# A change to a kernel

A Trainium2 kernel in raw Bass. Each change is traced through the code before it is run; then its result is given, and at the end why.

## The inputs

From the reference program:

~~~python
kernel_name = 'mk_hybrid_d2_jaxref_r4_50afb2'
~~~

The reference program's inputs, by name, type and shape:

~~~text
L0_attn_a_x: float32 [8, 1024, 256]
L0_attn_a_Wq: float32 [256, 256]
L0_attn_a_bq: float32 [256]
L0_attn_a_Wk: float32 [256, 256]
L0_attn_a_bk: float32 [256]
L0_attn_a_Wv: float32 [256, 256]
L0_attn_a_bv: float32 [256]
L0_attn_b_q_w: float32 [1024, 256]
L0_attn_b_k_w: float32 [256, 256]
L0_attn_b_v_w: float32 [256, 256]
L0_attn_b_o_w: float32 [256, 1024]
L0_attn_b_dw_r: float32 [256, 1, 7]
L0_attn_b_pw_r: float32 [256, 256]
L0_attn_b_dw_i: float32 [256, 1, 7]
L0_attn_b_pw_i: float32 [256, 256]
L0_attn_b_gate_w: float32 [256, 256]
L0_attn_b_alpha_raw: float32 [1]
L0_ffn_Wg: float32 [8, 256]
L0_ffn_W1: float32 [8, 256, 1024]
L0_ffn_b1: float32 [8, 1024]
L0_ffn_W2: float32 [8, 1024, 256]
L0_ffn_b2: float32 [8, 256]
L1_attn_a_Wq: float32 [256, 512]
L1_attn_a_Wk: float32 [256, 512]
L1_attn_a_Wv: float32 [256, 512]
L1_attn_a_Wo: float32 [512, 256]
L1_attn_b_Wqkv: float32 [768, 256]
L1_attn_b_bqkv: float32 [768]
L1_attn_b_Wout: float32 [256, 256]
L1_attn_b_bout: float32 [256]
L1_ffn_weight: float32 [256, 256]
L1_ffn_aux_weight1: float32 [256, 256]
L1_ffn_aux_weight2: float32 [256, 256]
L1_ffn_bias: float32 [256]
~~~

## The kernel

This version passes the check below. Parts that the changes do not touch are left out, as marked.

~~~python
from contextlib import ExitStack
import numpy as np
import concourse.bass as bass
from concourse import mybir
P = 128
F32 = mybir.dt.float32
BF16 = mybir.dt.bfloat16
F16 = mybir.dt.float16
F32R = mybir.dt.float32r
U32 = mybir.dt.uint32
I32 = mybir.dt.int32
ALU = mybir.AluOpType
ACT = mybir.ActivationFunctionType
AX_X = mybir.AxisListType.X
BATCH, SEQ, HID = 8, 1024, 256
HC = HID // P
TB = SEQ // P
NT = BATCH * TB
# ... lines 19 to 21 left out
def skewed(eng, count, phases, unroll=2):
    latest = max(delay for delay, _ in phases)
    def step(at, slot):
        for delay, run in phases:
            index = at - delay
            if isinstance(at, int) and not 0 <= index < count:
                continue
            run(index, (slot - delay) % unroll)
    first = latest + unroll
    first += -first % unroll
    blocks = (count - first) // unroll
    if blocks < 2:
        first, blocks = 0, 0
    for at in range(first):
        step(at, at % unroll)
    if blocks:
        with eng.Fori(first, first + (blocks - 1) * unroll + 1, unroll) as at:
            for u in range(unroll):
                step(at + u, u)
    for at in range(first + blocks * unroll, count + latest):
        step(at, at % unroll)
class Chain:
    def __init__(self, eng, sem):
        self.eng, self.sem, self.n = eng, sem, 0
    def then(self, ins):
        ins.then_inc(self.sem, 1)
        self.n += 1
        self.eng.wait_ge(self.sem, self.n)
def variances(nc, c, R, var_ready, tiles=slice(0, NT)):
    raw, mean, var, diff = R.raw[:, tiles], R.mean[:, tiles], R.var[:, tiles], R.diff[:, tiles]
    c.then(nc.vector.tensor_tensor(mean, raw[:, :, 1], raw[:, :, 4], ALU.add))
    c.then(nc.vector.tensor_tensor(diff, raw[:, :, 1], raw[:, :, 4], ALU.subtract))
    c.then(nc.vector.tensor_tensor(var, raw[:, :, 2], raw[:, :, 5], ALU.add))
    c.then(nc.vector.tensor_tensor(diff, diff, diff, ALU.mult))
    c.then(nc.vector.tensor_scalar(diff, diff, 0.25, EPS, ALU.mult, ALU.add))
    c.then(nc.vector.scalar_tensor_tensor(out=var, in0=var, scalar=1.0 / HID, in1=diff, op0=ALU.mult, op1=ALU.add))
    nc.vector.tensor_scalar(mean, mean, -0.5, None, ALU.mult).then_inc(var_ready, 1)
def scales(nc, c, R, tiles=slice(0, NT)):
    c.then(nc.vector.reciprocal(R.rstd[:, tiles], R.var[:, tiles]))
    c.then(nc.vector.tensor_tensor(R.shift[:, tiles], R.mean[:, tiles], R.rstd[:, tiles], ALU.mult))
def layernorm_scales(nc, dve, R, step, var_ready, std_ready, tiles=slice(0, NT)):
    c = Chain(dve, step)
    variances(nc, c, R, var_ready, tiles)
    dve.wait_ge(std_ready, 1)
    scales(nc, c, R, tiles)
    return c
def std_of_var(nc, act, R, var_ready, std_ready, tiles=slice(0, NT), count=1):
    act.wait_ge(var_ready, count)
    nc.scalar.activation(R.var[:, tiles], R.var[:, tiles], ACT.Sqrt).then_inc(std_ready, 1)
# ... lines 71 to 74 left out
class Stage:
    finished, cleared = [], []
    def __init__(self, nc, tag):
        self.nc, self.tag, self.ctx, self.sem_ctx, self.sems = nc, tag, ExitStack(), ExitStack(), []
    def __enter__(self):
        return self
    def sb(self, name, shape, dt=F32):
        return self.ctx.enter_context(self.nc.sbuf_tensor(f"{self.tag}_{name}", shape, dt))
    def ps(self, name, shape=(P, 512), dt=F32):
        return self.ctx.enter_context(self.nc.psum_tensor(f"{self.tag}_{name}", list(shape), dt))
    def sem(self, name):
        self.sems.append(self.sem_ctx.enter_context(self.nc.semaphore(f"{self.tag}_{name}")))
        return self.sems[-1]
    @staticmethod
    def clear_finished(eng):
        for sems, sem_ctx in Stage.finished:
# ... lines 91 to 101 left out
    def __init__(self, nc):
        self.stack, self.left = ExitStack(), ()
        self.block = self.stack.enter_context(nc.Block())
    def wait_left(self, eng):
        for s, count in self.left:
            eng.wait_ge(s, count)
def row_of(tensor, i):
    return tensor[:, bass.ds(i, 1), :].rearrange("p a b -> p (a b)")
def tanh_ffn(nc, R, tag, sem_, bias, out=None):
    sem = sem_
    RING, AHEAD = 4, 4
    with ExitStack() as ctx:
        def sb(name, shape, dt=F32):
            return ctx.enter_context(nc.sbuf_tensor(f"{tag}_{name}", shape, dt))
        def ps(name, shape, dt=F32):
            return ctx.enter_context(nc.psum_tensor(f"{tag}_{name}", shape, dt))
        split = out is not None
# ... lines 119 to 129 left out
        step, var_ready, std_ready = sem("step"), sem("var_ready"), sem("std_ready")
        stored = sem("stored")
        psT_ready, xT_ready, psY_ready = sem("psT_ready"), sem("xT_ready"), sem("psY_ready")
        pre_ready, th_ready, x_ready = sem("pre_ready"), sem("th_ready"), sem("x_ready")
        wc_high, wc_ready, xT_high = sem("wc_high"), sem("wc_ready"), sem("xT_high")
        with nc.Block() as block:
# ... lines 136 to 224 left out
            def _(pool):
                Stage.clear_finished(pool)
# ... lines 227 to 243 stand in the diff
        zero = sb("zero", [P, 1], U32)
        ban = [ps(f"bank{i}") for i in range(8)]
        q_loaded = [sem(f"q_loaded{q}") for q in range(QUARTERS)]
        def load_quarter(sp, e, q):
# ... lines 248 to 250 left out
            else:
                rows = slice((q - 2) * QF * P, (q - 1) * QF * P)
# ... lines 253 to 258 left out
        w_high, w_ready, b2_ready = sem("w_high"), sem("w_ready"), sem("b2_ready")
        HALF = SEQ // 2
        ROWS = BATCH * E
        RING = 16
        with Stage(nc, tag + "r") as rt:
            xn = rt.sb("xn", [P, RING, HID])
            L, Lx, Lsum = rt.sb("L", [P, NT, E]), rt.sb("Lx", [P, NT, E]), rt.sb("Lsum", [P, NT])
# ... lines 266 to 273 left out
                qkv, wo = rt.sb("qkv", [P, 3 * HC, HID]), rt.sb("wo", [P, HC, HID])
# ... lines 275 to 286 left out
            with nc.Block() as block:
# ... lines 288 to 362 left out
                def _(act):
                    std_of_var(nc, act, R, r_["var_ready"], r_["std_ready"])
                    act.wait_ge(r_["scaled"], 1)
                    def normalize(i):
                        if i >= RING:
                            act.wait_ge(stored[i // 4 % PARTS], 16 * (i // RING))
                        nc.scalar.activation(xn[:, i % RING], R.X[:, i, :], ACT.Identity, bias=R.shift[:, i:i + 1],
                                             scale=R.rstd[:, i:i + 1]).then_inc(r_["act_xn"], 1)
# ... lines 371 to 381 left out
                    for i in mine[early:split_at]:
# ... lines 383 to 389 stand in the diff
                            act.wait_ge(weights_turned, max(n + 1, 3))
                            to = flat[:, n * 4 * P:(n + 1) * 4 * P] if n < 3 else wo[:].rearrange("p c r -> p (c r)")
# ... lines 392 to 415 left out
                    nc.vector.memset(R.turnstile[:], 0.0).then_inc(r_["scaled"], 1)
# ... lines 417 to 459 left out
                def _(pool):
# ... lines 461 to 465 left out
                    def normalize(i):
                        if i >= RING:
                            pool.wait_ge(stored[i // 4 % PARTS], 16 * (i // RING))
                        nc.gpsimd.tensor_scalar(xn[:, i % RING], R.X[:, i, :], R.rstd[:, i:i + 1], R.shift[:, i:i + 1],
                                                ALU.mult, ALU.add).then_inc(r_["pool_xn"], 1)
                    mine = [i for i in range(NT) if shared_out(i)]
                    for i in mine[:12]:
                        normalize(i)
                    for q in range(QUARTERS):
# ... lines 475 to 481 stand in the diff
        gate_g = gate[:].rearrange("p e b -> p (e b)")
        index_g = index[:].rearrange("p e b -> p (e b)")
        with Stage(nc, tag + "e") as ex:
            U = 2 * PE_
            rows, y = R.rows, R.y
            ex_in, exT = ex.sb("ex_in", [P, 2, 2, HID]), ex.sb("exT", [P, 2, 2, HC, 2 * P], F32R)
# ... lines 488 to 491 left out
            bias = ex.sb("bias", [P, 2, NF])
# ... lines 493 to 496 left out
            rows_ready, x_turned, xT_ready, up_done, h_ready = (ex.sem("rows_ready"), ex.sem("x_turned"), ex.sem("xT_ready"),
                                                               ex.sem("up_done"), ex.sem("h_ready"))
            x_high, h_low = ex.sem("x_high"), ex.sem("h_low")
            PARTS = ((0, 0), (0, 1), (1, 0))
            down_done, pre_ready, y_ready, turns = (ex.sem("down_done"), ex.sem("pre_ready"), ex.sem("y_ready"),
                                                     [ex.sem("turns0"), ex.sem("turns1")])
            joined = Joined(nc)
            block = joined.block
            @block.sync
            def _(sp):
                with sp.Fori(1, E) as e:
# ... lines 508 to 513 stand in the diff
            def _(pool):
                def fetch(t, s):
                    pair = rows[:, s, :]
# ... lines 517 to 545 left out
            def _(pe):
# ... lines 547 to 555 left out
                def up(t, s):
                    par = s // PE_
                    pe.wait_ge(xT_ready, t + 1)
                    if s % PE_ == 0:
                        pe.wait_ge(w_ready, t + 2)
                    for f in range(NF):
                        bank = bh[f % 4]
                        if f >= 4 or past(t, 1):
# ... lines 564 to 570 stand in the diff
                    par = s // PE_
                    if s % PE_ == 0:
                        pe.wait_ge(w_ready, t + QUARTERS)
                    pe.wait_ge(h_low, NF * t + NF)
                    for u in range(2):
                        if past(t, 1):
                            pe.wait_ge(pre_ready, 2 * t - 1 + u)
# ... lines 578 to 584 stand in the diff
            @block.scalar
            def _(act):
                def split_w(t, s):
                    if isinstance(t, int) and t < QUARTERS:
                        return
                    q, par = s % QUARTERS, s // QUARTERS
                    loads = 2 if q == QUARTERS - 1 else 1
                    act.wait_ge(q_loaded[q], loads * (4 * (t - q) + 16))
                    if past(t, 2 * PE_):
                        if q < 2:
# ... lines 595 to 601 stand in the diff
                        act.wait_ge(bias_ready, t + PE_)
                    for f in range(NF):
                        act.wait_ge(up_done, NF * t + f + 1)
                        if f == 0 and past(t, 2):
                            act.wait_ge(down_done, t - 1)
                        if f % 2 == 0 and (f >= 4 or past(t, 1)):
                            act.wait_ge(h_low, NF * t + f - 2)
                        for to in (hT[:, s % 2, 0, f], h[:, f % 4]):
                            last = nc.scalar.activation(to, bh[f % 4][:, 0:2 * P], ACT.Gelu_apprx_tanh,
# ... lines 611 to 616 stand in the diff
                    q, par = s % QUARTERS, s // QUARTERS
                    if isinstance(t, int) and t < QUARTERS:
                        return
# ... lines 620 to 626 stand in the diff
                        if past(t, U):
                            dve.wait_ge(h_ready, NF * (t - PE_))
                        nc.vector.tensor_scalar(bias[:, s // PE_], b1[:, bass.ds(t * (NF // PE_), NF)], 0.0, None, ALU.add
                                                ).then_inc(bias_ready, PE_)
# ... lines 631 to 659 left out
                def stats(t, s):
                    if isinstance(t, int) and PAIRS - PE_ <= t < PAIRS - 2:
                        for b in (2 * (s % PE_), 2 * (s % PE_) + 1):
                            dve.wait_ge(R.row_back[b], 16 * (before + 1))
                            for j in range(TB):
# ... lines 665 to 674 stand in the diff
    BINS = (CH // 2 + 1 - LOW, CH // 2 - LOW)
    FROM = (LOW, CH // 2 + LOW)
    CB = SEQ // CH
    TAPS = 7
    HEADS, KV, HD, E = 16, 4, 64, 8
    PRS = HEADS // 2
    T = CB * LOW
    ON_PE = (HC - 1, 1)
    PAIRS = [(c, r) for c in range(HC) for r in range(2)]
# ... lines 684 to 689 left out
    with Stage(nc, "sp") as st:
        sb, ps, sem = st.sb, st.ps, st.sem
# ... lines 692 to 695 left out
        xn = sb("xn", [P, 4, HID])
# ... lines 697 to 715 left out
        H = part(16).rearrange("p (k d) -> p k d", k=G)
        xT = part(20).rearrange("p (k c t) -> p k c t", k=G, c=HC)
        bank = [ps(f"bank{i}") for i in range(8)]
# ... lines 719 to 721 left out
        for name, to in (("gate_w", gwT), ("q_w", qwT), ("k_w", None), ("v_w", vwT), ("pw_r", pwT[0]), ("pw_i", pwT[1]), ("o_w", owT)):
# ... lines 723 to 728 left out
        for n, (src, staged, to) in enumerate(jobs):
# ... lines 730 to 737 left out
        c_loaded, k_loaded, wg_loaded, alpha_loaded = sem("c_loaded"), sem("k_loaded"), sem("wg_loaded"), sem("alpha_loaded")
        step, var_ready, std_ready, scaled = sem("step"), sem("var_ready"), sem("std_ready"), sem("scaled")
        FIRST, REST = slice(0, NT // 2), slice(NT // 2, NT)
# ... lines 741 to 744 left out
        xn_ready, xp_ready, f_done, f_ready = (sem(n) for n in "xn_ready xp_ready f_done f_ready".split())
# ... lines 746 to 753 left out
        XT_done, xT_ready, L_done, L_copied, LT_done, L_ready = (sem(n) for n in "XT_done xT_ready L_done L_copied LT_done L_ready".split())
# ... lines 755 to 762 left out
        with joined.stack:
# ... lines 764 to 1018 left out
                def normalize(i):
                    if i >= 4:
                        act.wait_ge(f_done, i // 2 - 1)
                    nc.scalar.activation(xn[:, i % 4], R.X[:, i, :], ACT.Identity, scale=R.rstd[:, i:i + 1], bias=R.shift[:, i:i + 1]
                                         ).then_inc(xn_ready, 1)
# ... lines 1024 to 1241 left out
                def close(u):
                    s = u % STEPS
                    dve.wait_ge(gx_in[s], 16 * 4 * (u // STEPS + 1))
                    if u >= 1:
                        dve.wait_ge(Y_done, u)
                    for k in range(G):
                        dve.wait_ge(H_done, G * u + k + 1)
                        nc.vector.scalar_tensor_tensor(out=H[:, k], in0=gx[:, s, k], scalar=1.0, in1=yb[k][:, 0:HID],
                                                       op0=ALU.add, op1=ALU.mult).then_inc(H_ready, 1)
# ... lines 1251 to 1319 left out
            def _(pool):
# ... lines 1321 to 1331 left out
                for b in range(BATCH):
# ... lines 1333 to 1337 left out
                    for c in range(HC):
                        for k in range(G):
                            for r in range(2):
                                for t in range(STEPS):
                                    first = b % SLOTS * CB + 2 * (G * t + k)
# ... lines 1343 to 1363 stand in the diff
        QT, KT = sb("QT", [P, 2, UT, 2, P]), sb("KT", [P, 2, UT, 2, P])
        QTg, KTg = sb("QTg", [P, 2, UT, P]), sb("KTg", [P, 2, UT, P])
        V = sb("V", [P, 2, UT, P])
        KW, KQe = sb("KW", [P, 2, 2, P]), sb("KQe", [P, 2, 2, P])
        U, Ug = sb("U", [P, 2, P]), sb("Ug", [P, 2, P])
        WT, OT = sb("WT", [P, 2, P]), sb("OT", [P, 2, 2 * UT, P], F32R)
        O = sb("O", [P, UT, P])
        state = sb("state", [P, 2, UT, 3, DK])
# ... lines 1372 to 1385 stand in the diff
            return head_rows((h + 2) % HG)
        def tile(t):
            return t // UT
        def place(t):
            return tile(t) // 2 % 2, t % UT, tile(t) % 2
# ... lines 1391 to 1411 left out
        with joined.stack:
# ... lines 1413 to 1431 stand in the diff
                    pe.wait_ge(s_["KT_ready"], halves_to(tile(t)))
# ... lines 1433 to 1448 left out
                def turn_W(t):
                    pe.wait_ge(s_["WT_ready"], t + 1)
                    pe.wait_ge(s_["U_ready"], t + 1)
                    nc.tensor.transpose(bU[:, 3 * P:4 * P], WT[:, t % 2], R.ident[:]).then_inc(s_["W_turned"], 1)
                def turn_KQ(t):
                    at = place(t)
                    if t >= 1:
                        pe.wait_ge(s_["U_ready"], t)
# ... lines 1457 to 1468 stand in the diff
                        cols = slice((2 * half + k) * P, (2 * half + k + 1) * P)
                        for m, (a, b, c) in enumerate((a, b, c) for a, b in PARTS for c in range(HC)):
                            last = nc.tensor.matmul(bank[:, 2 * k * P:2 * (k + 1) * P], w[:, a, n, c, cols], xnT[:, b, c],
                                                    start=(m == 0), stop=(m == 2 * len(PARTS) - 1))
                    last.then_inc(s_[("QT_done", "KT_done")[n]], 1)
# ... lines 1474 to 1532 left out
                    pe.wait_ge(s_["V_ready"], tile(t) + 1)
# ... lines 1534 to 1546 left out
                def state_products(t):
                    for m, of in ((0, head_rows), (1, turned_rows)):
                        for h in range(HG):
                            nc.tensor.matmul(bX[head_rows(h), HID + m * DK:HID + (m + 1) * DK], KQe[:, t % 2, 0, head_rows(h)],
                                             KW[:, t % 2, m, of(h)], start=True, stop=True, tile_position=(0, h * DK))
                    for h in range(HG):
# ... lines 1553 to 1561 stand in the diff
                        pe.wait_ge(s_["w_ready"], n + 1)
                    project(n, half, bank)
                pe.wait_ge(s_["w_ready"], 4)
                for t in range(NU + 3):
# ... lines 1566 to 1611 left out
                        last.then_inc(s_["C_done"], 1)
                    if 1 <= t <= NU and updates(t - 1):
# ... lines 1614 to 1624 stand in the diff
                def copy_turned(n, half, p, bank):
                    to, done, ready = ((QT, "QT_done", "QT_ready"), (KT, "KT_done", "KT_ready"))[n]
# ... lines 1627 to 1629 left out
                    nc.scalar.copy(to[:, p % 2, 2 * half:2 * half + 2].rearrange("p u j t -> p (u j t)"), bank[:]).then_inc(s_[ready], 1)
# ... lines 1631 to 1656 left out
                def copy_KQ(t):
                    act.wait_ge(s_["turned"], t + 1)
                    if t >= 1:
                        act.wait_ge(s_["W_turned"], t)
                    nc.scalar.copy(KW[:, t % 2, 0], bU[:, P:2 * P]).then_inc(s_["K_ready"], 1)
# ... lines 1662 to 1675 stand in the diff
                        copy_WT(t - 1)
                    if 1 <= t <= NU:
# ... lines 1678 to 1686 left out
                    if 3 <= in_pair < 7 and p + 1 < NT // 2:
                        copy_turned(*divmod(in_pair - 3, 2), p + 1, bJ)
                    if t >= 2:
# ... lines 1690 to 1702 stand in the diff
                    nc.vector.tensor_tensor(low, bJ[:], high.bitcast(F32), ALU.subtract).then_inc(s_["xT_ready"], 1)
                def update(t):
                    dve.wait_ge(s_["S_done"], updates_to(t))
                    new = bX[:, HID:HID + 3 * DK].rearrange("p (m v) -> p m v", m=3)
                    old, to = state[:, tile(t) % 2, t % UT], state[:, (tile(t) + 1) % 2, t % UT]
                    if t >= UT:
                        dve.wait_ge(s_["C_done"], t - UT + 2)
                    if carries(t):
                        dve.wait_ge(s_["S_ready"], updates_to(t - UT))
                        ins = nc.vector.scalar_tensor_tensor(out=to, in0=old, scalar=DECAY, in1=new, op0=ALU.mult, op1=ALU.add)
                    else:
                        ins = nc.vector.tensor_copy(to, new)
                    ins.then_inc(s_["S_ready"], 1)
# ... lines 1716 to 1720 left out
                    nc.vector.tensor_copy(O[:, t % UT], bX[:, O_AT]).then_inc(s_["O_copied"], 1)
# ... lines 1722 to 1734 left out
                def residual(i):
                    dve.wait_ge(s_["out_done"], i + 1)
                    nc.vector.tensor_tensor(R.X[:, i, :], R.X[:, i, :], mixed(i)[:, 0:HID], ALU.add).then_inc(s_["x_ready"], 1)
# ... lines 1738 to 1747 stand in the diff
                    if 2 <= t < NU + 2 and updates(t - 2):
# ... lines 1749 to 1754 stand in the diff
                        ins = nc.vector.bn_stats(R.raw[:, late, :], R.X[:, late, :])
                        if late == NT - 1:
                            c.then(ins)
# ... lines 1758 to 1764 stand in the diff
                        if mixed(m) is bX:
                            residual(m)
# ... lines 1767 to 1776 left out
            def _(pool):
# ... lines 1778 to 1786 stand in the diff
                def decayed(to, of, ready, done, i):
# ... lines 1788 to 1792 left out
                def decayed_U(t):
# ... lines 1794 to 1796 left out
                    nc.gpsimd.tensor_tensor(Ug[:, t % 2], U[:, t % 2], decay_t[:], ALU.mult).then_inc(s_["Ug_ready"], 1)
                def low_O(t):
# ... lines 1799 to 1807 stand in the diff
                        decayed_U(t - 1)
# ... lines 1809 to 1820 left out
def window_attention(nc, R, A, C):
    H, D, WIN = 16, 16, 128
    BLOCK = P // 2
    REST = BLOCK
# ... lines 1825 to 1827 left out
    VRING, RING, BANKS = 4, 4, 3
    FIRST, REST_TILES = slice(0, TB), slice(TB, NT)
# ... lines 1830 to 1834 left out
    PLANE = H // 2 * 2 * D
    ROWS = 32
    GROUPS = P // ROWS
    SET = 2 * GROUPS
    SETS = NT * HC
    HALF = 4 * P
    ITEMS = 16
# ... lines 1842 to 1844 left out
    XRING = 4
# ... lines 1846 to 1864 left out
        sb, sem = st.sb, st.sem
# ... lines 1866 to 1868 left out
        bank = [st.ps(f"bank{i}") for i in range(8)]
        bS, bT, bO, bJ = bank[0:4], bank[4:6], bank[6], bank[7]
# ... lines 1871 to 1875 left out
        xn, xnT = sb("xn", [P, XRING, HID]), sb("xnT", [P, 2, HC, SEQ], F32R)
# ... lines 1877 to 1896 left out
        s_ = {n: sem(n) for n in names}
# ... lines 1898 to 1966 left out
                def normalize(i):
                    if i >= XRING:
                        b, j = divmod(i - XRING, TB)
                        pool.wait_ge(s_["item_done"], items_to(position(b, TURNS[j // 2])))
                    nc.gpsimd.tensor_scalar(xn[:, i % XRING], R.X[:, i, :], R.rstd[:, i:i + 1], R.shift[:, i:i + 1],
                                            ALU.mult, ALU.add).then_inc(s_["xn_ready"], 1)
# ... lines 1973 to 2260 left out
                    nc.vector.memset(R.turnstile[:], 0.0).then_inc(s_["scaled"], 1)
# ... lines 2262 to 2362 left out
    sem = sem_
# ... lines 2364 to 2373 left out
        def sb(name, shape, dt=F32):
            return ctx.enter_context(nc.sbuf_tensor(f"la_{name}", shape, dt))
        def ps(name, shape, dt=F32):
            return ctx.enter_context(nc.psum_tensor(f"la_{name}", shape, dt))
# ... lines 2378 to 2383 left out
        xn = sb("xn", [P, 4, HID])
# ... lines 2385 to 2397 left out
        before, centre = sb("before", [P, NT, E]), sb("centre", [P, NT, E])
        x_loaded = [sem(f"x_loaded{b}") for b in range(BATCH)]
        qk_loaded = sem("qk_loaded")
        loaded, w_done, w_ready = sem("loaded"), sem("w_done"), sem("w_ready")
        step, counted, var_ready, std_ready, scaled = sem("step"), sem("counted"), sem("var_ready"), sem("std_ready"), sem("scaled")
        xn_ready, xT_done, xT_ready = sem("xn_ready"), sem("xT_done"), sem("xT_ready")
# ... lines 2404 to 2602 left out
                def variances(g):
                    a, b = GROUPS[g]
                    dve.wait_ge(counted, b)
                    raw, mean, var, diff = R.raw[:, a:b], R.mean[:, a:b], R.var[:, a:b], R.diff[:, a:b]
                    c.then(nc.vector.tensor_tensor(mean, raw[:, :, 1], raw[:, :, 4], ALU.add))
                    c.then(nc.vector.tensor_tensor(diff, raw[:, :, 1], raw[:, :, 4], ALU.subtract))
                    c.then(nc.vector.tensor_tensor(var, raw[:, :, 2], raw[:, :, 5], ALU.add))
                    c.then(nc.vector.tensor_tensor(diff, diff, diff, ALU.mult))
                    c.then(nc.vector.tensor_scalar(diff, diff, 0.25, EPS, ALU.mult, ALU.add))
                    c.then(nc.vector.scalar_tensor_tensor(out=var, in0=var, scalar=1.0 / HID, in1=diff, op0=ALU.mult, op1=ALU.add))
                    nc.vector.tensor_scalar(mean, mean, -0.5, None, ALU.mult).then_inc(var_ready, 1)
                def scales(g):
                    a, b = GROUPS[g]
                    dve.wait_ge(std_ready, g + 1)
                    c.then(nc.vector.reciprocal(R.rstd[:, a:b], R.var[:, a:b]))
                    nc.vector.tensor_tensor(R.shift[:, a:b], R.mean[:, a:b], R.rstd[:, a:b], ALU.mult).then_inc(scaled, 1)
# ... lines 2619 to 2693 left out
                def normalize(i):
                    pool.wait_ge(scaled, group_of(i) + 1)
                    if i >= 4:
                        pool.wait_ge(xT_done, (i - 4) // 2 + 1)
                    nc.gpsimd.tensor_scalar(xn[:, i % 4], R.X[:, i, :], R.rstd[:, i:i + 1], R.shift[:, i:i + 1],
                                            ALU.mult, ALU.add).then_inc(xn_ready, 1)
# ... lines 2700 to 2738 left out
def hybrid_kernel(nc, A, C, out):
    Stage.finished.clear()
    Stage.cleared.clear()
    with ExitStack() as ctx:
        def sem(name):
            return ctx.enter_context(nc.semaphore(name))
        def sb(name, shape, dt=F32):
            return ctx.enter_context(nc.sbuf_tensor(name, shape, dt))
        R = Resident()
        R.fetched = [sem(f"fetched{n}") for n in range(4)]
        R.row_back = [sem(f"row_back{b}") for b in range(BATCH)]
        R.x_out, R.tallied = sem("x_out"), sem("tallied")
        R.rows, R.y = sb("rows", [P, BATCH, 2], U32), sb("y", [P, 2, 2, HID])
        R.scattered = [sem(f"scattered{b}") for b in range(BATCH)]
        R.X = sb("X", [P, NT, HID])
        R.raw = sb("raw", [P, NT, 6])
        R.mean, R.var, R.rstd = sb("mean", [P, NT]), sb("var", [P, NT]), sb("rstd", [P, NT])
        R.shift, R.diff = sb("shift", [P, NT]), sb("diff", [P, NT])
        R.ident = sb("ident", [P, P])
        R.turnstile = sb("turnstile", [1, 1])
        R.L, R.wg_sum = sb("L", [P, NT, 8]), sb("wg_sum", [P, 8])
# ... lines 2760 to 2767 left out
        R.xn_dram = nc.dram_tensor("xn_dram", (BATCH * SEQ, HID), F32).ap()
        R.sum_dram = nc.dram_tensor("sum_dram", (BATCH * SEQ, HID), F32).ap()
        R.qkvT_dram = nc.dram_tensor("qkvT_dram", (P, HC, 3 * HID), F32).ap()
        R.outT_dram = nc.dram_tensor("outT_dram", (P, HC, HID), F32).ap()
        R.centred_dram = nc.dram_tensor("centred_dram", (P, HC, HID), F32).ap()
        R.gate_dram = nc.dram_tensor("gate_dram", (P, HID), F32).ap()
        with Stage(nc, "la") as la:
# ... lines 2775 to 2782 stand in the diff
def shape_constants():
    token = np.arange(P)
# ... lines 2785 to 2803 left out
    gamma, place = 0.99, np.arange(P)
    power = gamma ** (place[None, :] - place[:, None]).astype(np.float64)
    last = (np.arange(NT) % TB == TB - 1)[None, :]
# ... lines 2807 to 2847 left out
~~~

## The check

Each version is built for the chip and then run in the instruction-level simulator with its race detector on. The run must end, and the outputs must be finite and agree with the reference within bounds. A version can fail by a data race, a semaphore race, a deadlock, NaN or inf, wrong values, a read of memory that it has not written, or a refusal by the build. The simulator fills memory that was never written with NaN and refuses most reads of bytes that still belong to an earlier tile.

## Change 1, to the kernel above

~~~diff
--- before.py
+++ after.py
@@ -227,17 +227,21 @@
                 for i in range(NT):
                     pool.wait_ge(th_ready, i + 1)
                     nc.gpsimd.tensor_tensor(R.X[:, i, :], R.X[:, i, :], th[:, i % 4], ALU.add).then_inc(x_ready, 1)
-def top_k_experts(nc, R, tag, A, C, before, with_weights=False):
+def top_k_experts(nc, R, tag, A, C, before, with_weights=False, opening=None):
     E, F, K = 8, 1024, 128
     NF = F // P
     ROUNDS = K // 8
     PAIRS = E * BATCH // 2
     PE_ = BATCH // 2
+    QUARTERS, QF = 4, NF // 2
+    kept = ExitStack()
+    w_raw = kept.enter_context(nc.sbuf_tensor(f"{tag}_w_raw", [P, QUARTERS, F], F32))
+    w_even = kept.enter_context(nc.sbuf_tensor(f"{tag}_w_even", [P, 2, QUARTERS, F], F32R))
+    if opening:
+        opening.place(kept, w_raw, w_even)
     with Stage(nc, tag) as st:
         sb, ps, sem = st.sb, st.ps, st.sem
-        QUARTERS, QF = 4, NF // 2
-        w_raw = sb("w_raw", [P, QUARTERS, F])
-        w_parts = sb("w_parts", [P, 2, 2, QUARTERS, F], F32R)
+        w_parts = (w_even, sb("w_odd", [P, 2, QUARTERS, F], F32R))
         b1_rows, b1 = sb("b1_rows", [E * NF, P]), sb("b1", [P, E * NF])
         b2_raw, b2 = sb("b2_raw", [P, HID]), sb("b2", [P, 2, HID])
         gate, index = sb("gate", [P, E, BATCH]), sb("index", [P, E, BATCH], U32)
@@ -383,7 +387,7 @@
                         normalize(i)
                     for q in range(QUARTERS):
                         act.wait_ge(q_loaded[q], 32 if q == QUARTERS - 1 else 16)
-                        nc.scalar.copy(w_parts[:, 0, 0, q], w_raw[:, q]).then_inc(w_high, 1)
+                        nc.scalar.copy(w_parts[0][:, 0, q], w_raw[:, q]).then_inc(w_high, 1)
                     if with_weights:
                         flat = qkv[:].rearrange("p a b -> p (a b)")
                         for n in range(4):
@@ -475,7 +479,7 @@
                         pool.wait_ge(w_high, q + 1)
                         if q == QUARTERS - 1:
                             nc.gpsimd.tensor_copy(b2[:, 0], b2_raw[:]).then_inc(b2_ready, PE_)
-                        nc.gpsimd.tensor_tensor(w_parts[:, 0, 1, q], w_raw[:, q], w_parts[:, 0, 0, q].bitcast(F32), ALU.subtract
+                        nc.gpsimd.tensor_tensor(w_parts[0][:, 1, q], w_raw[:, q], w_parts[0][:, 0, q].bitcast(F32), ALU.subtract
                                                 ).then_inc(w_ready, 1)
                     for i in mine[12:]:
                         normalize(i)
@@ -508,6 +512,9 @@
                     for q in range(QUARTERS):
                         sp.wait_ge(w_ready, QUARTERS * (e - 1) + q + 1)
                         load_quarter(sp, e, q)
+                if opening:
+                    sp.wait_ge(w_ready, PAIRS)
+                    opening.load(sp)
                 for b in range(BATCH - 2):
                     fetch_result(sp, R, b, before)
             @block.gpsimd
@@ -564,7 +571,7 @@
                             pe.wait_ge(h_ready, NF * t + f - 3)
                         steps = [(c, a, b) for c in range(HC) for a, b in PARTS]
                         for n, (c, a, b) in enumerate(steps):
-                            last = nc.tensor.matmul(bank[:, 0:2 * P], w_parts[:, par, a, c, f * P:(f + 1) * P], exT[:, s % 2, b, c],
+                            last = nc.tensor.matmul(bank[:, 0:2 * P], w_parts[par][:, a, c, f * P:(f + 1) * P], exT[:, s % 2, b, c],
                                                     start=(n == 0), stop=(n == len(steps) - 1))
                         last.then_inc(up_done, 1)
                 def down(t, s):
@@ -578,7 +585,7 @@
                         steps = [(f, a, b) for f in range(NF) for a, b in PARTS]
                         for n, (f, a, b) in enumerate(steps):
                             last = nc.tensor.matmul(by[u][:, 0:HID], hT[:, s % 2, a, f, u * P:(u + 1) * P],
-                                                    w_parts[:, par, b, 2 + f // QF, f % QF * HID:(f % QF + 1) * HID],
+                                                    w_parts[par][:, b, 2 + f // QF, f % QF * HID:(f % QF + 1) * HID],
                                                     start=(n == 0), stop=(n == len(steps) - 1))
                     last.then_inc(down_done, 1)
                 skewed(pe, PAIRS, [(0, turn_x), (1, up), (2, down)], unroll=U)
@@ -595,7 +602,7 @@
                             act.wait_ge(up_done, NF * (t - q - PE_))
                         else:
                             act.wait_ge(down_done, t - q - PE_)
-                    nc.scalar.copy(w_parts[:, par, 0, q], w_raw[:, q]).then_inc(w_high, 1)
+                    nc.scalar.copy(w_parts[par][:, 0, q], w_raw[:, q]).then_inc(w_high, 1)
                 def gelu(t, s):
                     par = s // PE_
                     if s % PE_ == 0:
@@ -611,6 +618,11 @@
                                                         bias=bias[:, par, f:f + 1])
                         last.then_inc(h_ready, 1)
                 skewed(act, PAIRS, [(0, split_w), (4, gelu)], unroll=U)
+                if opening:
+                    act.wait_ge(down_done, PAIRS - PE_)
+                    opening.cast(act)
+                    opening.root(act)
+                    opening.normalize(act)
             @block.vector
             def _(dve):
                 def split_w(t, s):
@@ -620,7 +632,7 @@
                     dve.wait_ge(w_high, t + 1)
                     if q == QUARTERS - 1:
                         nc.vector.tensor_copy(b2[:, par], b2_raw[:]).then_inc(b2_ready, PE_)
-                    nc.vector.tensor_tensor(w_parts[:, par, 1, q], w_raw[:, q], w_parts[:, par, 0, q].bitcast(F32), ALU.subtract
+                    nc.vector.tensor_tensor(w_parts[par][:, 1, q], w_raw[:, q], w_parts[par][:, 0, q].bitcast(F32), ALU.subtract
                                             ).then_inc(w_ready, 1)
                 def split_xT(t, s):
                     if s % PE_ == 0:
@@ -665,10 +677,24 @@
                                 last = nc.vector.bn_stats(R.raw[:, b * TB + j, :], R.X[:, b * TB + j, :])
                         if t == PAIRS - 3:
                             last.then_inc(R.tallied, 1)
+                def open_statistics(t, s):
+                    if isinstance(t, int) and t == PAIRS - 1:
+                        dve.wait_ge(R.row_back[0], 16 * (before + 1))
+                        opening.statistics(dve)
+                def open_scales(t, s):
+                    if isinstance(t, int) and t == PAIRS - 1:
+                        opening.scales_and_weights(dve)
                 Stage.clear_finished(dve)
-                skewed(dve, PAIRS, [(3, split_xT), (4, split_h), (5, add_b2), (5, weigh), (0, split_w), (7, stats)], unroll=U)
+                if opening:
+                    skewed(dve, PAIRS, [(3, split_xT), (4, split_h), (4, open_statistics), (5, add_b2), (5, weigh), (4, open_scales), (0, split_w)],
+                           unroll=U)
+                else:
+                    skewed(dve, PAIRS, [(3, split_xT), (4, split_h), (5, add_b2), (5, weigh), (0, split_w), (7, stats)], unroll=U)
             joined.left = ((y_ready, 2 * PAIRS), (turns[1], PAIRS))
+            joined.products = (down_done, PAIRS)
             joined.tallies = before + 1
+    if not opening:
+        kept.close()
     return joined
 def spectral_attention(nc, R, A, C, joined):
     CH, LOW, SLOTS, STEPS, G = 64, 4, 3, 2, 4
@@ -1343,21 +1369,71 @@
                                     ins = nc.gpsimd.tensor_copy(XK[:, b % 2, c, k, r, t].rearrange("p (h f) -> p h f", f=LOW)[:, :, r:],
                                                                 XF[:, c, first:first + 2, r * CH // 2 + r:r * CH // 2 + LOW])
                     ins.then_inc(XK_ready, 1)
-def second_order_attention(nc, R, A, C, joined):
+class SecondOrderOpening:
+    FIRST = slice(0, TB)
+    def __init__(self, nc, R, A):
+        self.nc, self.R, self.A = nc, R, A
+        self.stage = Stage(nc, "so")
+        names = "step var_ready std_ready scaled rows_ready q_loaded k_loaded v_loaded o_loaded w_high w_ready".split()
+        self.sems = {n: self.stage.sem(n) for n in names}
+        self.rows = R.L[:].rearrange("p i e -> p (i e)").rearrange("p (j d) -> p j d", j=2)
+    def place(self, kept, w_raw, w_even):
+        self.kept = kept
+        raw = w_raw[:].rearrange("p q f -> p (q f)")
+        parts = w_even[:].rearrange("p a q f -> p (a q f)")
+        dense = 3 * HC * 2 * HID
+        self.raw = raw[:, 0:dense]
+        self.w_raw = self.raw.rearrange("p (n c d) -> p n c d", n=3, c=HC)
+        self.wo_raw = raw[:, dense:].rearrange("p (u d) -> p u d", d=HID)
+        self.w = parts[:, 0:2 * dense].rearrange("p (a n c d) -> p a n c d", a=2, n=3, c=HC)
+        self.wo = parts[:, 2 * dense:].rearrange("p (a u d) -> p a u d", a=2, d=HID)
+    def load(self, sp):
+        for n, name in enumerate("qkv"):
+            sp.dma_start(self.w_raw[:, n], self.A[f"L1_attn_a_W{name}"].rearrange("(c p) d -> p c d", p=P)).then_inc(self.sems[f"{name}_loaded"], 16)
+        wo_rows = self.A["L1_attn_a_Wo"].rearrange("(u p) d -> p u d", p=P)
+        for h in range(4):
+            to, of = ((h + 2) % 4 * 32, h * 32)
+            sp.dma_start(self.wo_raw[to:to + 32], wo_rows[of:of + 32]).then_inc(self.sems["o_loaded"], 16)
+    def cast(self, act):
+        for n, name in enumerate("qkv"):
+            act.wait_ge(self.sems[f"{name}_loaded"], 16)
+            self.nc.scalar.copy(self.w[:, 0, n], self.w_raw[:, n]).then_inc(self.sems["w_high"], 1)
+        act.wait_ge(self.sems["o_loaded"], 4 * 16)
+        self.nc.scalar.copy(self.wo[:, 0], self.wo_raw).then_inc(self.sems["w_high"], 1)
+    def root(self, act):
+        std_of_var(self.nc, act, self.R, self.sems["var_ready"], self.sems["std_ready"], self.FIRST)
+    def normalize(self, act):
+        act.wait_ge(self.sems["scaled"], 1)
+        for j in range(2):
+            self.nc.scalar.activation(self.rows[:, j], self.R.X[:, j, :], ACT.Identity, scale=self.R.rstd[:, j:j + 1], bias=self.R.shift[:, j:j + 1]
+                                      ).then_inc(self.sems["rows_ready"], 1)
+    def statistics(self, dve):
+        self.chain = Chain(dve, self.sems["step"])
+        for i in range(TB):
+            last = self.nc.vector.bn_stats(self.R.raw[:, i, :], self.R.X[:, i, :])
+        self.chain.then(last)
+    def scales_and_weights(self, dve):
+        variances(self.nc, self.chain, self.R, self.sems["var_ready"], self.FIRST)
+        self.low_weights(dve, 0)
+        dve.wait_ge(self.sems["std_ready"], 1)
+        scales(self.nc, self.chain, self.R, self.FIRST)
+        self.nc.vector.memset(self.R.turnstile[:], 0.0).then_inc(self.sems["scaled"], 1)
+        self.low_weights(dve, 1)
+        self.low_weights(dve, 2)
+    def low_weights(self, dve, n):
+        dve.wait_ge(self.sems["w_high"], n + 1)
+        self.nc.vector.tensor_tensor(self.w[:, 1, n], self.w_raw[:, n], self.w[:, 0, n].bitcast(F32), ALU.subtract).then_inc(self.sems["w_ready"], 1)
+def second_order_attention(nc, R, A, C, joined, opening):
     H, DK = 16, 32
     HG = 4
     UT = H // HG
     NU = NT * UT
     DECAY = 0.99 ** P
-    with Stage(nc, "so") as st:
+    with opening.kept, opening.stage as st:
         sb, ps, sem = st.sb, st.ps, st.sem
-        raw = sb("raw", [P, 3 * HC * H * DK])
-        w_raw = raw[:].rearrange("p (n c d) -> p n c d", n=3, c=HC)
+        raw, w, wo, wo_raw = opening.raw, opening.w, opening.wo, opening.wo_raw
         AB = raw[:, 0:4 * HG * P].rearrange("p (b h m t) -> p b h m t", b=2, h=HG, m=2)
         PT = raw[:, 4 * HG * P:6 * HG * P].rearrange("p (b h t) -> p b h t", b=2, h=HG)
-        wo_raw = sb("wo_raw", [P, UT, HID])
-        w = sb("w", [P, 2, 3, HC, H * DK], F32R)
-        wo = sb("wo", [P, 2, UT, HID], F32R)
         masks = sb("masks", [P, 2, P])
         decay_t, to_end = sb("decay_t", [P, P]), sb("to_end", [P, NT])
         xn, xnT = sb("xn", [P, 2, HID]), sb("xnT", [P, 2, HC, 2 * P], F32R)
@@ -1372,14 +1448,15 @@
         PARTS = ((0, 0), (0, 1), (1, 0))
         O_AT = slice(HID + 3 * DK, HID + 3 * DK + P)
         rows4 = ps("rows", (P, HG, 512))
-        bU, bC, bX, bJ = (ps(f"bank{n}") for n in "UCXJ")
-        names = """loaded step var_ready std_ready scaled xn_ready xT_done xT_ready QT_done QT_ready KT_done KT_ready V_done V_ready
-                   q_loaded k_loaded v_loaded o_loaded w_high w_ready xT_high O_copied O_high
+        bU, bJ, bC, bX = (ps(f"bank{n}") for n in "UJCX")
+        names = """loaded xn_ready xT_done xT_ready QT_done QT_ready KT_done KT_ready V_done V_ready xT_high O_copied O_high
                    QTg_ready KTg_ready row_done AB_ready PT_ready turned K_ready KQe_ready U_done U_ready Ug_ready C_done WT_ready
                    W_turned W_ready O_ready S_done S_ready out_done x_ready""".split()
         s_ = {n: sem(n) for n in names}
-        FIRST, REST = slice(0, NT // 2), slice(NT // 2, NT)
-        STATS_AT = 4 * UT
+        s_.update(opening.sems)
+        NEXT, REST = slice(TB, NT // 2), slice(NT // 2, NT)
+        NEXT_AT, STATS_AT = 2, 4 * UT
+        NEXT_DONE = NEXT_AT + (NT // 2 - TB) // 2
         def head_rows(h):
             return slice(h * DK, (h + 1) * DK)
         def crossed_rows(h):
@@ -1413,19 +1490,13 @@
             block = joined.block
             @block.sync
             def _(sp):
-                joined.wait_left(sp)
-                for n, name in enumerate("qkv"):
-                    sp.dma_start(w_raw[:, n], A[f"L1_attn_a_W{name}"].rearrange("(c p) d -> p c d", p=P)).then_inc(s_[f"{name}_loaded"], 16)
-                wo_rows = A["L1_attn_a_Wo"].rearrange("(u p) d -> p u d", p=P)
-                for h in range(HG):
-                    sp.dma_start(wo_raw[crossed_rows(h)], wo_rows[head_rows(h)]).then_inc(s_["o_loaded"], 16)
+                sp.wait_ge(*joined.products)
                 for to, name in ((masks[:, 0], "upper"), (masks[:, 1], "lower"), (decay_t[:], "decay_t"), (to_end[:], "to_end")):
                     sp.dma_start(to, C[name]).then_inc(s_["loaded"], 16)
                 for b in range(BATCH - 2, BATCH):
                     fetch_result(sp, R, b, 1)
             @block.tensor
             def _(pe):
-                joined.wait_left(pe)
                 def keys_queries(t):
                     at = place(t)
                     pe.wait_ge(s_["QT_ready"], halves_to(tile(t)))
@@ -1457,12 +1528,15 @@
                     nc.tensor.transpose(bU[:, P:2 * P], KT[(slice(None), *at)], R.ident[:])
                     nc.tensor.transpose(bU[:, 2 * P:3 * P], QT[(slice(None), *at)], R.ident[:]).then_inc(s_["turned"], 1)
                 def turn_x(p):
-                    pe.wait_ge(s_["xn_ready"], 2 * p + 2)
-                    if p >= 1:
+                    of = xn if p else opening.rows
+                    if p:
+                        pe.wait_ge(s_["xn_ready"], 2 * p)
                         pe.wait_ge(s_["V_ready"], 2 * p)
+                    else:
+                        pe.wait_ge(s_["rows_ready"], 2)
                     for c in range(HC):
                         for j in range(2):
-                            last = nc.tensor.transpose(bJ[:, (2 * c + j) * P:(2 * c + j + 1) * P], xn[:, j, c * P:(c + 1) * P], R.ident[:])
+                            last = nc.tensor.transpose(bJ[:, (2 * c + j) * P:(2 * c + j + 1) * P], of[:, j, c * P:(c + 1) * P], R.ident[:])
                     last.then_inc(s_["xT_done"], 1)
                 def project(n, half, bank):
                     for k in range(2):
@@ -1553,9 +1627,8 @@
                         last = nc.tensor.matmul(bX[head_rows(h), HID + 2 * DK:HID + 3 * DK], KQe[:, t % 2, 1, head_rows(h)],
                                                 V[:, tile(t) % 2, t % UT, head_rows(h)], start=True, stop=True, tile_position=(0, h * DK))
                     last.then_inc(s_["S_done"], 1)
-                for _ in range(30):
-                    nc.tensor.matmul(bC[:, 0:P], R.ident[:], R.ident[:], start=True, stop=True)
                 turn_x(0)
+                joined.wait_left(pe)
                 pe.wait_ge(s_["xT_ready"], 1)
                 for n, half, bank in ((0, 0, bJ), (0, 1, bX), (1, 0, bC), (1, 1, bU)):
                     if half == 0:
@@ -1614,11 +1687,6 @@
                         state_products(t - 1)
             @block.scalar
             def _(act):
-                joined.wait_left(act)
-                std_of_var(nc, act, R, s_["var_ready"], s_["std_ready"], FIRST)
-                for n, name in enumerate("qkv"):
-                    act.wait_ge(s_[f"{name}_loaded"], 16)
-                    nc.scalar.copy(w[:, 0, n], w_raw[:, n]).then_inc(s_["w_high"], 1)
                 def copy_xT(p):
                     act.wait_ge(s_["xT_done"], p + 1)
                     nc.scalar.copy(xnT[:, 0].rearrange("p c t -> p (c t)"), bJ[:]).then_inc(s_["xT_high"], 1)
@@ -1662,14 +1730,14 @@
                     nc.scalar.activation(KQe[:, t % 2].rearrange("p m t -> p (m t)"), bU[:, P:3 * P], ACT.Copy, scale=to_end[:, 0:1]
                                          ).then_inc(s_["KQe_ready"], 1)
                 copy_xT(0)
-                act.wait_ge(s_["o_loaded"], HG * 16)
-                nc.scalar.copy(wo[:, 0], wo_raw[:]).then_inc(s_["w_high"], 1)
                 for n, half, bank in ((0, 0, bJ), (0, 1, bX), (1, 0, bC), (1, 1, bU)):
                     copy_turned(n, half, 0, bank)
                 act.wait_ge(s_["loaded"], 4 * 16)
                 for t in range(NU + 2):
+                    if t == NEXT_DONE + 1:
+                        std_of_var(nc, act, R, s_["var_ready"], s_["std_ready"], NEXT, 2)
                     if t == STATS_AT + NT // 2 + 1:
-                        std_of_var(nc, act, R, s_["var_ready"], s_["std_ready"], REST, 2)
+                        std_of_var(nc, act, R, s_["var_ready"], s_["std_ready"], REST, 3)
                     if 1 <= t <= NU:
                         copy_U(t - 1)
                     if 1 <= t <= NU:
@@ -1690,13 +1758,7 @@
                         high_O(t - 2)
             @block.vector
             def _(dve):
-                joined.wait_left(dve)
-                dve.wait_ge(R.tallied, joined.tallies)
-                c = layernorm_scales(nc, dve, R, s_["step"], s_["var_ready"], s_["std_ready"], FIRST)
-                nc.vector.memset(R.turnstile[:], 0.0).then_inc(s_["scaled"], 1)
-                for n in range(3):
-                    dve.wait_ge(s_["w_high"], n + 1)
-                    nc.vector.tensor_tensor(w[:, 1, n], w_raw[:, n], w[:, 0, n].bitcast(F32), ALU.subtract).then_inc(s_["w_ready"], 1)
+                c = opening.chain
                 def low_xT(p):
                     dve.wait_ge(s_["xT_high"], p + 1)
                     high, low = (xnT[:, part].rearrange("p c t -> p (c t)") for part in range(2))
@@ -1738,10 +1800,11 @@
                 def stats(i):
                     dve.wait_ge(s_["x_ready"], i + 1)
                     nc.vector.bn_stats(R.raw[:, i, :], R.X[:, i, :])
+                joined.wait_left(dve)
                 low_xT(0)
+                dve.wait_ge(s_["w_high"], 4)
+                nc.vector.tensor_tensor(wo[:, 1], wo_raw, wo[:, 0].bitcast(F32), ALU.subtract).then_inc(s_["w_ready"], 1)
                 dve.wait_ge(s_["loaded"], 4 * 16)
-                dve.wait_ge(s_["w_high"], 4)
-                nc.vector.tensor_tensor(wo[:, 1], wo_raw[:], wo[:, 0].bitcast(F32), ALU.subtract).then_inc(s_["w_ready"], 1)
                 for t in range(NU + 4):
                     if 2 <= t < NU + 2:
                         copy_O(t - 2)
@@ -1749,6 +1812,18 @@
                         update(t - 2)
                     if t < NU:
                         mask_AB(t)
+                    if NEXT_AT <= t < NEXT_DONE:
+                        for early in range(TB + 2 * (t - NEXT_AT), TB + 2 * (t - NEXT_AT) + 2):
+                            dve.wait_ge(R.row_back[early // TB], 32)
+                            ins = nc.vector.bn_stats(R.raw[:, early, :], R.X[:, early, :])
+                        if t == NEXT_DONE - 1:
+                            c.then(ins)
+                    if t == NEXT_DONE:
+                        variances(nc, c, R, s_["var_ready"], NEXT)
+                    if t == NEXT_DONE + 2:
+                        dve.wait_ge(s_["std_ready"], 2)
+                        scales(nc, c, R, NEXT)
+                        nc.vector.memset(R.turnstile[:], 0.0).then_inc(s_["scaled"], 1)
                     if STATS_AT <= t < STATS_AT + NT // 2:
                         late = t - STATS_AT + NT // 2
                         dve.wait_ge(R.row_back[late // TB], 32)
@@ -1758,7 +1833,7 @@
                     if t == STATS_AT + NT // 2:
                         variances(nc, c, R, s_["var_ready"], REST)
                     if t == STATS_AT + NT // 2 + 2:
-                        dve.wait_ge(s_["std_ready"], 2)
+                        dve.wait_ge(s_["std_ready"], 3)
                         scales(nc, c, R, REST)
                         nc.vector.memset(R.turnstile[:], 0.0).then_inc(s_["scaled"], 1)
                     for m in mixes_at(t):
@@ -1778,9 +1853,9 @@
                 joined.wait_left(pool)
                 pool.wait_ge(s_["scaled"], 1)
                 def normalize(i):
-                    if i == NT // 2:
-                        pool.wait_ge(s_["scaled"], 2)
-                    if i >= 2:
+                    if i in (TB, NT // 2):
+                        pool.wait_ge(s_["scaled"], 2 if i == TB else 3)
+                    if i >= 4:
                         pool.wait_ge(s_["xT_done"], i // 2)
                     nc.gpsimd.tensor_scalar(xn[:, i % 2], R.X[:, i, :], R.rstd[:, i:i + 1], R.shift[:, i:i + 1],
                                             ALU.mult, ALU.add).then_inc(s_["xn_ready"], 1)
@@ -1799,9 +1874,8 @@
                     pool.wait_ge(s_["O_high"], t + 1)
                     nc.gpsimd.tensor_tensor(OT[:, 1, t % (2 * UT)], O[:, t % UT], OT[:, 0, t % (2 * UT)].bitcast(F32), ALU.subtract
                                             ).then_inc(s_["O_ready"], 1)
-                normalize(0)
-                normalize(1)
                 pool.wait_ge(s_["w_ready"], 4)
+                pool.wait_ge(s_["QT_ready"], 1)
                 pool.wait_ge(s_["loaded"], 4 * 16)
                 for t in range(NU + 2):
                     if 1 <= t <= NU and carries(t - 1):
@@ -2775,8 +2849,9 @@
             local_attention(nc, R, A, C, la.sem)
         joined = top_k_experts(nc, R, "m2", A, C, 0)
         spectral_attention(nc, R, A, C, joined)
-        joined = top_k_experts(nc, R, "m4", A, C, 1, True)
-        second_order_attention(nc, R, A, C, joined)
+        opening = SecondOrderOpening(nc, R, A)
+        joined = top_k_experts(nc, R, "m4", A, C, 1, True, opening)
+        second_order_attention(nc, R, A, C, joined, opening)
         window_attention(nc, R, A, C)
         with Stage(nc, "t8") as t8:
             tanh_ffn(nc, R, "t8", t8.sem, A["L1_ffn_bias"], out)
~~~

### Trace

1. Inventory of the hunks.
- `top_k_experts` gains `opening`. `w_raw` (4096 words) and `w_even` (8192 words) go into an ExitStack `kept`; `w_odd` stays in the stage. All `w_parts[:, par, ...]` become `w_parts[par][:, ...]`.
- m4's sync queue gains `opening.load`. Its scalar queue gains cast, root and normalize. Its vector queue gains `open_statistics` and `open_scales`, and drops `stats`.
- `joined.products = (down_done, PAIRS)` is new, and m2 closes `kept`.
- `SecondOrderOpening` has 12 semaphores, views into `w_raw`, `w_even` and `R.L`, and the moved first steps.
- `second_order_attention` takes the views and reorders its banks to U, J, C, X. It drops several `wait_left` calls, splits statistics into FIRST/NEXT/REST, takes rows 0 and 1 from `opening.rows`, and starts its own normalizing later.
- `hybrid_kernel` makes the opening and passes it.

2. Shapes. `dense = 3*2*2*256 = 3072`, so `w_raw` splits into 3072 words [3, 2, 512] and 1024 words [4, 256]. `w_even` holds 6144 words [2, 3, 2, 512] and 2048 words [2, 4, 256]: exactly 8192. `R.L` is 64*8 = 512 words, viewed as [2, 256]. `AB` takes words 0..2047 and `PT` takes 2048..3071 of `raw`, both inside. F32R views are written by copy and subtract as before. No view leaves its tensor.

3. When may `w_raw` be overwritten? There are 32 quarter splits: four by pool, then vector for t = 4..31. Each subtract waits for `w_high`, so it follows the scalar read, and increments `w_ready`. `sp.wait_ge(w_ready, PAIRS)` is 32, reached only after `split_w(31)`. The last ordinary load (e=7, q=3) waits for 28 and is consumed by that split.

4. When may `w_even` be overwritten? Expert e uses par e % 2, so the last expert, t = 28..31, uses `w_odd`. Expert 6 is t = 24..27. `act.wait_ge(down_done, PAIRS - PE_)` is 28: downs 0..27 have completed, and the ups of t ≤ 27 precede them. The Trainium skill (TensorE: Matmul & The Clock Gate) states that matmuls start and finish in program order, so the count covers both. The vector's low writes wait for the opening's `w_high`, which follows that wait.

5. Does the vector schedule reach the new phases once? `latest` is 5, so first = 13 rounded to 16, blocks = 2, with Fori bases 16 and 24. The largest in-loop t at delay 4 is 27, symbolic and skipped. The tail is at = 32..36. At 35 the order is `split_h(31)`, statistics, `add_b2(30)`, `weigh(30)`, scales; at 36, `add_b2(31)` and `weigh(31)`. Each new phase fires once.

6. Can the wait on `row_back[0]` at 35 hang? Batch 0's last pair is t = 28, weighed at 33. The sync queue reaches `fetch_result` after `w_ready` 32, given by the split at 31, and loads with no further wait. Batch 0's fetch therefore needs only work issued before 35, as far as printed lines show; pool's scatter and `fetch_result` bodies are left out. The removed `stats` also waited for batch 0 at at = 35 (delay 7, t = 28), but after `add_b2(30)`. That move matters only if scatter(28) needs pair 30, and nothing printed says so.

7. Can `open_scales` deadlock with scalar? Vector waits for `w_high` 1, then `std_ready`. Scalar must finish `gelu(31)`: its largest `h_low` wait is 8*31+6-2 = 252, supplied by `split_h(31)` as it interleaves. Its `down_done` wait is 30, and down(29) needs `pre_ready` 58 at most, from `add_b2(28)` at 33. Cast needs down 27 and the loads. Root needs `var_ready` 1, issued before vector blocks. Normalize needs `scaled`, issued before `low_weights(1)`. No cycle appears.

8. Same-engine hazards in the opening. Eight `bn_stats` write `raw`; the chain waits on the last one. The unchained `mean` scaling increments `var_ready`; scalar's root answers with `std_ready`, waited for before `scales` reads `mean`. `shift` is chained before the memset that raises `scaled`. Scalar reads X, `rstd` and `shift` behind `scaled`, which transitively includes the row fetch.

9. The new sync queue wait: masks, `decay_t` and `to_end` are written after `down_done` 32 only, while `y_ready` work may still run. What lies beneath? With `kept` at the bottom, the stage's first allocations start where m4's first stage allocation, `w_odd` (32 KiB), lay. The four DMAs cover 1024+512+256 bytes per partition. `w_odd`'s last reader is down(31). Allocation order closes this one, provided placement follows that order.

10. Scalar no longer waits in `second_order_attention`. `copy_xT(0)` writes `xnT` after `xT_done` 1, from PE's transposes placed before `joined.wait_left(pe)`. `xn` takes 2 KiB and `xnT` 4 KiB, ending at 7.75 KiB, still inside `w_odd`. The transposes complete after down(31). Later scalar writes follow `QT_done`, which PE gives after `wait_left`. Vector and pool still wait themselves.

11. PE writes `bJ` before `wait_left`, while `add_b2(31)` may read `by`. The new order `"UJCX"` makes `bJ` the sixth bank. The assignment of `by` is in lines 493 to 496, left out. If `by` holds the last two banks, now C and X, those are first written after `wait_left(pe)`. If the sixth is the x-turning bank, its readers finished before up(31), which waits for `xT_ready` 32. This is unresolved on print; the reorder points that way.

12. `R.L` as row storage: its m4 readers, if any, lie in the routing block, which closes before the expert block opens. PE reads it after `rows_ready` 2. Residual(0) rewrites X[0] only after PE's `out_done`, so scalar's read of X[0] is ordered.

13. Counts with rows 0 and 1 gone from pool. Pool's first are 2 and 3, giving `xn_ready` 2; `turn_x(1)` waits for 2*1 = 2. normalize(4) waits for `xT_done` 2, meaning `turn_x(1)` has read `xn`. p=31 waits for 62, and tiles 2..63 give 62. Pool's loop body is left out; the removed explicit calls were 0 and 1.

14. NEXT statistics. `NEXT_DONE = 2 + 24//2 = 14`; t = 2..13 covers tiles 8..31 exactly. Vector's variances come at 14, the scalar root at 15 with `var_ready` 2, and scales at 16 with `std_ready` 2. REST statistics run at t = 16..47, variances at 48, root at 49 with 3, scales at 50 with 3. Pool waits for `scaled` 2 at tile 8 and 3 at tile 32. `stats(i)` overwrites only the lowest tiles' `raw` by t = 14, outside NEXT.

15. Weights: `w_ready` gets 1, 2, 3 from the opening and 4 after `low_xT(0)`. `low_xT(0)` needs only `xT_high`. PE waits for 1, 2 and then 4. Pool's new `QT_ready` wait needs PE, scalar and vector, none of which needs pool's later work. `AB` is written only after PE passed `w_ready` 4, so the raw weights have been read.

16. Lifetimes: m4's stage exits above `kept`, then `with opening.kept, opening.stage` exits in reverse order. Opening semaphores are made before m4 and enter the finished list only at their own exit, as far as the class shows. The tallies dropped by m4 were waited for only in the removed line that is printed.

17. Weighing. No fault was found. The riskiest access is PE's transpose into `bJ` ahead of `wait_left`, relying on unseen bank assignments and the `"UJCX"` order; beside it stands scalar's write of `xnT`, closed by `w_odd` lying beneath and down(31) preceding the transposes. The forecast is a pass, with a remaining chance of a race there.

Verdict before the run: it passes the check (chance of passing: 82 in 100).

### Result

The version passed the check. It also gave the right result on a Trainium2 chip.

## Why change 1 passed

A near version failed with a semaphore race:

~~~text
SemaphoreRace: Pool (I-52773) clears semaphore 164:m4e_y_ready from 64 to 0 and is not ordered after DVE (I-48871)'s wait for it >= 64, which this update can make false again: on hardware the wait may pass before that, after it, or never.
~~~

From that version to this one:

~~~diff
--- before.py
+++ after.py
@@ -1801,8 +1801,8 @@
                     dve.wait_ge(s_["x_ready"], i + 1)
                     nc.vector.bn_stats(R.raw[:, i, :], R.X[:, i, :])
+                joined.wait_left(dve)
                 low_xT(0)
                 dve.wait_ge(s_["w_high"], 4)
                 nc.vector.tensor_tensor(wo[:, 1], wo_raw, wo[:, 0].bitcast(F32), ALU.subtract).then_inc(s_["w_ready"], 1)
-                joined.wait_left(dve)
                 dve.wait_ge(s_["loaded"], 4 * 16)
                 for t in range(NU + 4):
~~~

The easiest thing to break was the ordering of Pool's clear of m4's semaphores after every other engine's wait on them. Before the change `joined.wait_left(dve)` stood ahead of the memset that raised `scaled`, so Pool's `pool.wait_ge(s_["scaled"], 1)` also proved that the vector wait had passed. Now `scaled` is raised inside m4 by `scales_and_weights`, ahead of that wait, and proves nothing about it.

The new proof is `w_ready` at 4. Its fourth increment sits on the `wo[:, 1]` subtract, and in this version `joined.wait_left(dve)` stands before `low_xT(0)` and that subtract. Pool passes `pool.wait_ge(s_["w_ready"], 4)` only afterwards. PE is covered likewise: its `joined.wait_left(pe)` precedes the projections, hence `pool.wait_ge(s_["QT_ready"], 1)`.

In the near version the wait followed the subtract. Both Pool waits could then be met while the vector engine had not yet waited for `m4e_y_ready` to reach 64, and the message reports just that pair: Pool's clear from 64 to 0 against DVE's wait for 64. The rule comes from the message: a clear that can make a wait false again must be ordered after it. The clear's place is not printed; it likely follows those two Pool waits.

The trace in hindsight. No step decided this risk. Step 15 tests the waits on `w_ready` and `QT_ready` for counts, deadlock and the reuse of the raw weights, not for the clear, and step 16 speaks of semaphore lifetimes without asking whether the clear follows each engine's wait; the pass was reached without that reason. Step 1 is false in "12 semaphores": the `names` string lists 11. Step 6 rested on the left-out scatter and `fetch_result` bodies, step 11 on the unprinted assignment of `by`, step 12 on unseen readers of `R.L`, and step 9 on placement in allocation order. The result settles that the checker found no fault in these places.

To carry over. When a change raises a semaphore earlier or moves an engine's last wait on a finished stage's semaphores, check that some increment made after that wait still reaches the engine that clears them before the clear.
